# A change to a kernel

A Trainium2 kernel in raw Bass. Each change is traced through the code before it is run; then its result is given, and at the end why.

## The inputs

From the reference program:

~~~python
kernel_name = 'mk_perceiver_d2_seqx_r4_c86b9d'
~~~

The reference program's inputs, by name, type and shape:

~~~text
x: float32 [32, 64, 256]
ctx_768: float32 [32, 256, 192]
mask_BxS2_bk0: bool [32, 256]
L0_xattn_W_q: float32 [256, 512]
L0_xattn_W_k: float32 [192, 512]
L0_xattn_W_v: float32 [192, 512]
L0_xattn_W_o: float32 [512, 256]
L0_xattn_b_o: float32 [256]
L0_attn_wq: float32 [256, 256]
L0_attn_wk_a: float32 [64, 256]
L0_attn_wk_b: float32 [256, 64]
L0_attn_wv_a: float32 [64, 256]
L0_attn_wv_b: float32 [256, 64]
L0_attn_wo: float32 [256, 256]
L0_ffn_weight: float32 [256, 256]
L0_ffn_ln_gamma: float32 [256]
L0_ffn_ln_beta: float32 [256]
L1_xattn_Wq: float32 [256, 256]
L1_xattn_bq: float32 [256]
L1_xattn_Wk: float32 [256, 192]
L1_xattn_bk: float32 [256]
L1_xattn_Wv: float32 [256, 192]
L1_xattn_bv: float32 [256]
L1_xattn_Wo: float32 [256, 256]
L1_xattn_bo: float32 [256]
L1_attn_ln_scale: float32 [256]
L1_attn_ln_bias: float32 [256]
L1_attn_W_hidden: float32 [256, 1024]
L1_attn_b_hidden: float32 [1024]
L1_attn_W_qk: float32 [256, 128]
L1_attn_b_qk: float32 [128]
L1_attn_os_weight: float32 [2, 128]
L1_attn_os_bias: float32 [2, 128]
L1_attn_W_out: float32 [512, 256]
L1_attn_b_out: float32 [256]
L1_ffn_router_w: float32 [160, 256]
L1_ffn_expert_bias: float32 [160]
L1_ffn_w_gate: float32 [160, 128, 256]
L1_ffn_w_down: float32 [160, 256, 128]
L1_ffn_w_gate_shared: float32 [128, 256]
L1_ffn_w_down_shared: float32 [256, 128]
~~~

## The kernel

This version passes the check below. Parts that the changes do not touch are left out, as marked.

~~~python
from contextlib import ExitStack
from math import sqrt
import numpy as np
import concourse.bass as bass
from concourse import mybir
F32 = mybir.dt.float32
I32 = mybir.dt.int32
U32 = mybir.dt.uint32
U8 = mybir.dt.uint8
ALU = mybir.AluOpType
ACT = mybir.ActivationFunctionType
AX = mybir.AxisListType
P = 128
BATCHES, SEQ, DIM = 32, 64, 256
CTX, CDIM = 256, 192
TILES = BATCHES * SEQ // P
H0, D0 = 8, 64
H1, D1 = 16, 16
TOKENS = BATCHES * SEQ
EXPERTS, TOPK, INTER = 160, 8, 128
PAGE = 64
SLOTS = 32
DEEP = SLOTS // 8
PAIRS = TOKENS * TOPK
TURNS = -(-((PAIRS + EXPERTS * (PAGE - 1)) // PAGE) // SLOTS)
PAGES = SLOTS * TURNS
BLOCKS = PAGES // 2
DOUBLES = BLOCKS // 2
UNITS = DOUBLES // 2
AT_SP = 2
ROWS = PAGES * PAGE
CHUNKS = -(-PAGES // P)
PAGE_BITS = 9
NEAR = 4
WIDE = 272
NEG = -3.4028234663852886e38
# ... lines 37 to 56 left out
    "contexts_out": (29.86, 31.40, 34.26),
}
ORDER2 = {
    "keys_values": (-45.15, 141.55, 142.32, 155.65, 160.61, 161.37, 167.84, 168.99, 172.80),
    "stage_c": (108.02, 111.83, 120.60, 125.93, 126.69, 127.46, 128.22, 135.84, 137.36, 138.51, 143.46),
    "scores0": (171.27,),
    "softmax2": (182.32, 186.13, 210.14, 213.95),
    "softmax1": (178.13, 179.28, 188.04, 194.14),
    "softmax0": (177.37, 177.75, 201.76, 206.71),
    "softmax3": (183.85, 190.33, 195.66, 202.14),
    "mix": (212.81, 213.57, 216.24, 219.28, 221.57, 223.09, 224.24, 226.52, 229.19),
    "softmax4": (194.52, 198.33, 215.09, 217.76),
    "scores1": (188.42,),
    "softmax5": (196.80, 199.47, 200.99, 204.42),
    "softmax7": (203.66, 206.33, 211.66, 214.33),
    "softmax6": (204.04, 211.28, 220.81, 222.33),
    "stage_e": (236.05, 240.62, 251.29, 254.34, 257.01, 258.91, 263.86, 264.25, 266.53, 268.06, 268.82, 269.58, 272.25, 274.53, 276.06, 276.44, 277.20, 279.11, 281.01, 282.92, 284.44, 286.73, 291.30, 294.35, 298.54),
    "stage_f": (292.06, 293.59, 298.92, 300.82, 302.35, 303.49, 307.68, 314.16, 315.30, 317.21, 325.21, 340.83, 348.84, 349.22, 352.26, 367.89, 385.80, 386.56, 389.22, 398.37),
    "count_pages": (325.97,),
    "common_in": (946.29, 1045.74, 1096.80, 1115.47, 1132.62, 1150.91, 1185.96, 1220.64),
    "order_pages": (1195.49, 1222.54, 1474.02, 1489.26, 1585.67, 1718.65),
    "common_turn": (1114.71, 1125.00, 1137.95, 1168.44, 1182.91, 1207.30, 1249.98, 1287.70),
    "common_up": (1129.57, 1133.76, 1173.39, 1195.87, 1206.92, 1256.45, 1294.56, 1475.93),
    "common_down": (1177.58, 1185.20, 1219.87, 1315.89, 1465.26, 1482.79, 1570.81, 1675.21),
    "common_out": (1193.20, 1196.63, 1271.31, 1473.64, 1558.61, 1643.20, 1682.07, 1888.59),
}
class Chain:
    def __init__(self, nc, ctx, eng, name):
        self.eng, self.sem, self.n = eng, ctx.enter_context(nc.semaphore(name)), 0
    def link(self, ins):
        self.n += 1
        ins.then_inc(self.sem, 1)
        self.eng.wait_ge(self.sem, self.n)
    def reset(self):
        if self.n:
            self.eng.sem_clear(self.sem)
        self.n = 0
# ... lines 94 to 109 left out
def bc(ap, axis, n):
    shape = list(ap.shape)
    shape[axis] = n
    return ap.broadcast_to(shape)
def phase2_weights(a, sb):
    loads = []
    def const(dst, src):
        loads.append((dst, src))
    def weights(name, rows, cols, p=P):
        w = sb(name, [p, rows // p, cols])
        const(w[:, :, :], a[name].rearrange("(c p) n -> p c n", p=p))
        return w
    def spread(name, n):
        w = sb(name, [P, n])
        const(w[:, :], bc(a[name].rearrange("(a n) -> a n", a=1), 0, P))
        return w
    def column(name, n):
        w = sb(name, [P, n])
        const(w[:, :], a[name])
        return w
    wf = weights("wf", DIM, DIM)
    wqd, wod = weights("wqd", DIM, DIM), weights("wod", DIM, DIM)
    wka, wkb = weights("wka2", P, DIM), weights("wkb2", P, DIM)
    wva, wvb = weights("wva2", P, DIM), weights("wvb2", P, DIM)
    bqd, bkd, bvd = column("bqd", 2), column("bkd", 2), column("bvd", 2)
    bod = spread("bod", DIM)
    lns, lnb = spread("lns", DIM), spread("lnb", DIM)
    wh, bh, bg = weights("wh", DIM, 1024), spread("bh", 512), column("bg", 4)
    wqk, bqk = weights("wqk", DIM, P), column("bqk", 1)
    osw, osb = column("osw", 2), column("osb", 2)
    wout, bout = weights("wout", 512, DIM), spread("bout", DIM)
    wgs, wds = weights("wgs", DIM, P), weights("wds", P, DIM)
    wr, be = weights("wr", DIM, EXPERTS), spread("be", EXPERTS)
    tri, ones = weights("c_tri", P, P), weights("c_ones", P, P)
    owner = sb("owner", [P, EXPERTS])
    const(owner[:, :], bc(a["c_owner"], 0, P))
    page = column("c_page", CHUNKS)
    pairs = sb("pairs", [P, TILES * TOPK], U32)
    const(pairs[:, :], a["c_pairs"])
    half = sb("half", [P, 2 * D1])
    const(half[:, :], a["c_half"])
    tern = sb("tern", [P, 2, DIM])
    return (tern, wf, wqd, wod, wka, wkb, wva, wvb, bqd, bkd, bvd, bod, lns, lnb, wh, bh, bg, wqk, bqk, osw, osb, wout, bout,
            wgs, wds, wr, be, tri, ones, owner, page, pairs, half), loads
class Turns:
    def __init__(self, nc, sem, name, plan):
        self.name, self.plan = name, plan
        self.sem = {e: sem(f"{name}_{e}") for e in ("pe", "dve", "act", "pool")}
        self.per, self.at = plan.get(name, ({e: 0 for e in self.sem}, {}))
        self.n, self.seen = {}, {}
    def done(self, i, e, ins, event):
        n = self.n.setdefault(i, {k: 0 for k in self.sem})
        n[e] += 1
        assert self.at.get(event, (e, n[e])) == (e, n[e]) and not any(v[e] for k, v in self.n.items() if k > i), (self.name, event, i)
        self.seen[event] = (e, n[e])
        self.plan[self.name] = (n, self.seen)
        ins.then_inc(self.sem[e], 1)
    def wait(self, eng, events, i):
        if i >= 0:
            e, k = max(self.at.get(event, ("pe", 1)) for event in ([events] if isinstance(events, str) else events))
            eng.wait_ge(self.sem[e], i * self.per[e] + k)
# ... lines 171 to 180 left out
        else:
            first[4] += 1
            first[0] = max(first[0], first[2] + first[5][first[4]])
def later_keys(nc, a, G, D, bank, cT, kT, vv, weights, s_ctx):
    pe, act, sp = nc.tensor, nc.scalar, nc.sync
    wka, wkb, wva, wvb, bkd = weights
    def keys_values(i, banks_free=None):
        z = i % 2
        yield
        G.wait(sp, "v3", i - 2)
        sp.dma_start(cT[z][:, :, :], a["ctx2"][i]).then_inc(s_ctx[z], 16)
        yield
        pe.wait_ge(s_ctx[z], (i // 2 + 1) * 16)
        if i == 0:
            banks_free()
        for m in range(2):
            D.wait(pe, f"e{4 + m}", i - 1)
            pe.matmul(bank[m][:, :], wka[:, 0, m * P:(m + 1) * P], cT[z][:, 0, :], start=True, stop=False)
        yield
        for m in range(2):
            r = slice(64 * m, 64 * m + 64)
            G.done(i, "pe", pe.matmul(bank[m][:, :], wkb[r, 0, m * P:(m + 1) * P], cT[z][r, 1, :], start=False, stop=True), f"k{m}")
        for m in range(2):
            yield
            G.wait(act, f"k{m}", i)
            D.wait(act, "s1", i - 2)
            G.done(i, "act", act.activation(kT[z][:, m, :], bank[m][:, :], ACT.Identity, bias=bkd[:, m:m + 1]), f"k{m}e")
        yield
        for m in range(2):
            D.wait(pe, f"e{6 + m}", i - 1)
        for m in range(2):
            for t in range(2):
                q = 2 * m + t
                pe.matmul(bank[2 + m][:, t * DIM:(t + 1) * DIM], cT[z][:, 0, q * P:(q + 1) * P], wva[:, 0, :], start=(t == 0), stop=False,
                          skip_group_check=True)
        yield
        for t in range(2):
            for m in range(2):
                q, r = 2 * m + t, slice(64 * m, 64 * m + 64)
                G.done(i, "pe", pe.matmul(bank[2 + m][:, t * DIM:(t + 1) * DIM], cT[z][r, 1, q * P:(q + 1) * P], wvb[r, 0, :], start=False, stop=(t == 1),
                                          skip_group_check=True), f"v{q}")
        for m in range(2):
            yield
            G.wait(act, f"v{2 * m + 1}", i)
            D.wait(act, "pv", i - 2)
            G.done(i, "act", act.copy(vv[z][:, 2 * m:2 * m + 2, :], bank[2 + m][:, :].rearrange("p (c n) -> p c n", c=2)), f"v{m}e")
    return keys_values
def phase2(nc, a, turns, keys_values, routes, rings, sem, bank, X, XN, ident, small, dchain, pool_waits, resident, kT, vv, qs, qb, bg2, sc):
    tops, rates, spots, table, xs_d, xf_d = routes
    ex, pT, xw, slot_id, w, xgT, (hidden, h), s_rows, s_table, s_w = rings
    pe, dve, act, pool, sp = nc.tensor, nc.vector, nc.scalar, nc.gpsimd, nc.sync
    ph = ExitStack()
    with ph:
        def sb(name, shape, dt=F32):
            return ph.enter_context(nc.sbuf_tensor(name, shape, dt))
        def pair(name, shape, dt=F32):
            return [sb(f"{name}{z}", shape, dt) for z in range(2)]
# ... lines 238 to 248 left out
        sums = sb("sumsC", [P, 8, 2])
        rec = sb("recC", [P, 8, 2])
        recx = sb("recx", [P, 2, 2, P])
        recT = sb("recT", [P, 512])
        both = sb("bothC", [P, 512])
# ... lines 254 to 272 left out
        before = pair("before", [P, EXPERTS])
# ... lines 274 to 281 left out
        spot = sb("spot", [P, 2, EXPERTS])
# ... lines 283 to 311 left out
        for e in (pe, dve, pool):
            e.wait_ge(s_set, 11)
        dchain.reset()
        C, D, E, F, R, G, H = turns
        V, W, Y = (Count(nc, sem, n) for n in ("common_turn", "common_up", "common_down"))
        def halves(b):
            return b[:, 0:2 * P].rearrange("p (c n) -> p c n", c=2)
        def mean_var(S, i, st, x, name, scale=1.0, shift=1e-5):
            link(dve.bn_stats(st[:, 0:6], x))
            link(dve.bn_aggr(st[:, 6:8], st[:, 0:6]))
            S.done(i, "dve", dve.tensor_scalar(st[:, 8:9], st[:, 7:8], scale, shift, ALU.mult, ALU.add), name)
        def power(st):
            return pool.tensor_tensor(st[:, 9:10], st[:, 8:9], small[:, 0:1], ALU.pow)
        def stage_c(i):
            z = i % 2
            yield
            C.wait(pe, "qx", i - 1)
            D.wait(pe, "norm", i - 2)
            for c in range(2):
                last = pe.transpose(bank[4][:, c * P:(c + 1) * P], XN[:, i, c * P:(c + 1) * P], ident[:, :])
            C.done(i, "pe", last, "xqT")
# ... lines 333 to 399 left out
        def softmax(i, u):
# ... lines 401 to 405 left out
            yield
            D.wait(act, f"m{u}", i)
            D.wait(act, f"pT{u}", i - 1)
            D.wait(act, f"rec{m}", i - 1)
            for b in range(2):
                last = act.activation(ex[:, u, 256 * b:256 * b + 256], bank[hp][:, 256 * b:256 * b + 256], ACT.Exp,
                                      bias=nm[:, u, b:b + 1], accum_out=sums[:, u, b:b + 1])
# ... lines 413 to 415 left out
            if u >= 2:
                D.wait(pe, f"pT{u - 2}e", i)
            elif u == 0:
                D.wait(pe, "norm", i - 1)
                C.wait(pe, "qx", min(i + 1, TILES - 1))
            else:
                H.wait(pe, "x4", i - 1)
# ... lines 423 to 425 left out
            yield
            eng, en, copy = (dve, "dve", dve.tensor_copy) if u == 6 else (act, "act", act.copy)
            D.wait(eng, f"pT{u}", i)
            D.wait(eng, "pv", i - 1)
            D.done(i, en, copy(pT[:, u, :], bk[:, :]), f"pT{u}e")
        def mix(i):
            z = i % 2
            for m in range(2):
                yield
                D.wait(dve, [f"e{4 * m + u}" for u in range(4)], i)
                D.wait(dve, f"recx{m}", i - 1)
                D.done(i, "dve", dve.reciprocal(rec[:, 4 * m:4 * m + 4, :], sums[:, 4 * m:4 * m + 4, :]), f"rec{m}")
                yield
                D.wait(pool, f"rec{m}", i)
                D.wait(pool, "recT", i - 1)
                for b in range(2):
                    src = bc(rec[:, 4 * m:4 * m + 4, b:b + 1], 2, 2 * D1)
                    last = pool.tensor_tensor(recx[:, m, b, :].rearrange("p (u n) -> p u n", u=4), src,
                                              bc(half[:, :].rearrange("p (o n) -> p o n", o=1), 1, 4), ALU.mult)
                D.done(i, "pool", last, f"recx{m}")
            yield
            D.wait(pe, ("recx0", "recx1"), i)
            D.wait(pe, "pT7e", i)
            for m in range(2):
                for b in range(2):
                    last = pe.transpose(bank[5][:, (2 * m + b) * P:(2 * m + b + 1) * P], recx[:, m, b, :], ident[:, :])
            D.done(i, "pe", last, "recT")
            yield
            D.wait(pe, "pT6e", i)
            D.wait(pe, ("pT0e", "pT1e", "pT2e", "pT3e", "pT4e", "pT5e", "pT7e"), i)
            for m in range(2):
                for b in range(2):
                    at = (2 * m + b) * P
                    for kc in range(2):
                        q = 2 * b + kc
                        for hp in range(4):
                            u = 4 * m + hp
                            last = pe.matmul(bank[4][32 * hp:32 * hp + 32, at:at + P], vv[z][:, q, 32 * u:32 * u + 32],
                                             pT[:, u, q * P:(q + 1) * P], start=(kc == 0), stop=(kc == 1))
            D.done(i, "pe", last, "pv")
            yield
            D.wait(act, "recT", i)
            D.wait(act, "norm", i - 1)
            D.done(i, "act", act.copy(recT[:, :], bank[5][:, :]), "recTe")
            yield
            D.wait(dve, "pv", i)
            D.wait(dve, "recTe", i)
            D.done(i, "dve", dve.tensor_tensor(both[:, :], bank[4][:, :], recT[:, :], ALU.mult), "norm")
            D.wait(dve, "norm", i)
            D.wait(dve, "yp", i - 1)
            parts = both[:, :].rearrange("p (m b h t) -> p m b h t", m=2, b=2, h=2)
            for m in range(2):
                last = dve.tensor_tensor(oT[:, m, :].rearrange("p (b t) -> p b t", b=2), parts[:, m, :, 0, :], parts[:, m, :, 1, :], ALU.add)
            D.done(i, "dve", last, "ot")
            yield
            D.wait(pe, "ot", i)
            D.wait(pe, "recTe", i)
            for c in range(2):
                last = pe.matmul(bank[5][:, 0:DIM], oT[:, c, :], wod[:, c, :], start=(c == 0), stop=(c == 1))
            D.done(i, "pe", last, "yp")
        def stage_e(j):
            z = j % 2
            yield
            D.wait(dve, "yp", j)
            C.wait(dve, "xb", j)
            H.wait(dve, "xc", j - 1)
            H.wait(dve, "xbE", j - 1)
# ... lines 493 to 519 left out
            E.done(j, "act", act.copy(xTE[:, :, :], halves(bank[6])), "xT")
            yield
            E.wait(pe, "xT", j)
            R.wait(pe, "spot", j - 1)
            for c in range(2):
                last = pe.matmul(bank[7][:, 0:P], wqk[:, c, :], xTE[:, c, :], start=(c == 0), stop=(c == 1))
            E.done(j, "pe", last, "qk")
# ... lines 527 to 624 left out
        def grow(j):
            R.wait(pool, "spot", j)
            R.wait(pool, "ids", j - 1)
            pool.tensor_scalar(grown[:, 0, :], need[:, :], float(PAGE), None, ALU.mult)
            step(pool.tensor_tensor(grown[:, 1, :], more[:, :], fresh[:, 1, :], ALU.mult))
            pool.tensor_tensor(room[:, :], room[:, :], grown[:, 0, :], ALU.add)
            pool.tensor_tensor(lift[:, :], lift[:, :], grown[:, 0, :], ALU.add)
            R.done(j, "pool", pool.tensor_tensor(origin[:, :], origin[:, :], grown[:, 1, :], ALU.add), "grown")
        def stage_f(j):
# ... lines 634 to 653 left out
            yield
            F.wait(act, "lge", j)
            F.wait(act, "sel", j - 1)
            F.done(j, "act", act.activation(ez[:, :], lg[:, :], ACT.Exp, scale=-1.0), "ez")
# ... lines 658 to 661 left out
            link(dve.match_replace(out=ez[:, :], in_to_replace=top[:, :], in_values=rates[:, j, :], imm_value=1.0))
            R.wait(dve, "rank", j - 1)
            R.wait(dve, "before", j - 1)
            F.done(j, "dve", dve.tensor_scalar(sel[:, :], ez[:, :], 0.0, None, ALU.is_gt), "sel")
            yield
            F.wait(pool, "sel", j)
            R.wait(pool, "rank", j - 1)
            R.done(j, "pool", pool.tensor_tensor(before[z][:, :], before[1 - z][:, :], sel[:, :], ALU.add), "before")
            yield
            F.wait(pe, "sel", j)
            F.wait(pe, "lge", j)
            R.wait(pe, "before", j - 1)
            rank, after = bank[7][:, 0:EXPERTS], bank[7][:, 256:256 + EXPERTS]
            pe.matmul(rank, tri[:, 0, :], sel[:, :], start=True, stop=False)
            pe.matmul(rank, ones[:, 0, :], before[1 - z][:, :], start=False, stop=True)
            yield
            R.wait(pe, "before", j)
            R.done(j, "pe", pe.matmul(after, ones[:, 0, :], before[z][:, :], start=True, stop=True), "rank")
            yield
            R.wait(dve, "rank", j)
            R.wait(dve, "grown", j - 1)
            dve.tensor_copy(ends[z][:, 0:1], ends[1 - z][:, EXPERTS:EXPERTS + 1])
# ... lines 684 to 692 left out
            yield
            R.wait(dve, "spot", j)
            link(dve.tensor_tensor(spot[:, 0, :], spot[:, 0, :], spot[:, 1, :], ALU.add))
            link(dve.tensor_tensor(spots[:, j, :], spot[:, 0, :], sel[:, :], ALU.mult))
# ... lines 697 to 709 left out
            if j == TILES - 1:
                R.done(j, "pool", pool.memset(grown[:, 0, 0:1], 0.0), "grown")
        def count_pages(j):
            yield
            few, many = P * TOPK * j // PAGE, (P * TOPK * (j + 1) + EXPERTS * (PAGE - 1)) // PAGE
            unsure = [c for c in range(CHUNKS) if P * (c + 1) > few and P * c < many]
            for n, c in enumerate(unsure):
                last = dve.scalar_tensor_tensor(out=(late[:, :], spot[:, 0, :])[n % 2], in0=ends[j % 2][:, 1:], scalar=page[:, c:c + 1],
                                                in1=owner[:, :] if j < TILES - 1 else ones_e[:, :], op0=ALU.is_le, op1=ALU.mult, accum_out=counts[:, c, j:j + 1])
                if n % 2 and c < unsure[-1]:
                    link(last)
            R.done(j, "dve", last, "counted")
            R.wait(dve, "counted", j)
        def order_pages():
            ranks, onehot = expert, [buf[:, 0:PAGES] for buf in (th[:, :], hid[:, :], og[:, :], gt[:, :, :].rearrange("p c n -> p (c n)"))]
            numbers, row, junk = recT[:, 0:PAGES], gu[:, :, :].rearrange("p c n -> p (c n)")[:, 0:PAGES], [buf[:, 0:PAGES] for buf in (both[:, :], qk[:, :, :].rearrange("p c n -> p (c n)"))]
            words = [buf.bitcast(I32)[0:1, 0:PAGES] for buf in (recT[:, :], both[:, :], th[:, :])]
            yield
            D.wait(sp, "norm", TILES - 1)
            sp.dma_start(numbers, bc(a["c_pages"], 0, P)).then_inc(s_ids, 16)
            yield
            R.wait(dve, "counted", TILES - 1)
# ... lines 732 to 734 left out
            pe.wait_ge(s_sort, 1)
            R.wait(pe, "spot", TILES - 1)
            for c in range(CHUNKS):
                last = pe.matmul(bank[7][:, c * P:(c + 1) * P], bc(keys[:, 0, c:c + 1], 1, P), ident[:, :], start=True, stop=True)
            last.then_inc(s_pages, 1)
            yield
            dve.wait_ge(s_pages, 1)
            dve.wait_ge(s_ids, 16)
            D.wait(dve, "ot", TILES - 1)
            link(dve.scalar_tensor_tensor(out=row, in0=bank[7][:, 0:PAGES], scalar=float(1 << PAGE_BITS), in1=numbers, op0=ALU.mult, op1=ALU.add))
            for c in range(CHUNKS):
                last = dve.scalar_tensor_tensor(out=junk[c % 2], in0=row, scalar=keys[:, 1, c:c + 1], in1=bc(ones_e[:, 0:1], 1, PAGES), op0=ALU.is_lt, op1=ALU.mult,
# ... lines 747 to 770 left out
            last.then_inc(s_table, 1)
        def common_in():
            for n in range(TILES // 2):
                yield
                if n == 0:
                    D.wait(sp, [f"pT{u}" for u in range(8)], TILES - 1)
                V.wait(sp, "pe", n - 3)
                for z in range(2):
                    sp.wait_ge(s_xf[z], (n + 1) * 16)
                sp.dma_start(ex[:, 5 + n % 3, :].rearrange("p (g n) -> p g n", g=2), xf_d.rearrange("(q g p) n -> q p g n", g=2, p=P)[n]).then_inc(s_common[n % 3], 16)
        def common_turn():
            for n in range(TILES // 2):
                yield
# ... lines 784 to 794 left out
        def common_up():
            for n in range(TILES // 2):
                yield
                V.wait(pe, "act", n)
                W.wait(pe, "act", n - 2)
                for c in range(2):
                    last = pe.matmul(bank[2 + n % 2][:, 0:DIM], wgs[:, c, :], ex[:, n % 2, c * DIM:(c + 1) * DIM], start=(c == 0), stop=(c == 1))
                W.done("pe", last)
                W.wait(act, "pe", n)
                Y.wait(act, "pe", n - 2)
                W.done("act", act.activation(ex[:, 4, n % 2 * DIM:n % 2 * DIM + DIM], bank[2 + n % 2][:, 0:DIM], ACT.Silu))
        def common_down():
            for n in range(TILES // 2):
                yield
                if n == 0:
                    D.wait(pe, "norm", TILES - 1)
                    H.wait(pe, "x4", TILES - 1)
                    E.wait(pe, "x5", TILES - 1)
                W.wait(pe, "act", n)
                Y.wait(pe, "dve", n - 3)
                for z in range(2):
                    at = n % 2 * DIM + z * P
                    last = pe.matmul(bank[4 + n % 3][:, z * DIM:(z + 1) * DIM], ex[:, 4, at:at + P], wds[:, 0, :], start=True, stop=True)
                Y.done("pe", last)
        def common_out():
            for n in range(TILES // 2):
                yield
                Y.wait(dve, "pe", n)
                Y.done("dve", dve.tensor_tensor(X[:, 2 * n:2 * n + 2, :], bank[4 + n % 3][:, :].rearrange("p (g n) -> p g n", g=2), X[:, 2 * n:2 * n + 2, :], ALU.add))
# ... lines 824 to 833 left out
        def settled(eng):
            last = TILES // 2 - 1
            if eng is not dve:
                eng.wait_ge(s_table, 2)
                Y.wait(eng, "dve", last)
            if eng is not act:
                V.wait(eng, "act", last)
                W.wait(eng, "act", last)
            if eng is not pe:
                Y.wait(eng, "pe", last)
            R.wait(eng, "grown", TILES - 1)
        act.wait_ge(s_table, 1)
        E.wait(act, "yo", TILES - 1)
        for eng in (sp, pe, dve):
# ... lines 848 to 850 left out
    def __init__(self, nc, sem, name):
        self.sem = {e: sem(f"{name}_{e}") for e in ("pe", "dve", "act")}
    def done(self, e, ins):
        ins.then_inc(self.sem[e], 1)
    def wait(self, eng, e, b):
        if b >= 0:
            eng.wait_ge(self.sem[e], b + 1)
def load_numbers(nc, engine, words, m, n):
    return nc.values_load_multi_w_load_instructions(words[0:1, 8 * m:8 * m + n], engines=[engine])[1]
def load_weights(queue, a, which, slots, s):
    for expert, slot in zip(which, slots):
        queue.dma_start(slot, a["wexp"][bass.ds(expert, 1)].rearrange("a p n -> (a p) n"), bounds_check="skip_entire_dma").then_inc(s, 16)
def experts(nc, a, sem, bank, ident, table, xs_d, y_d, X, tops, rates, spots, wts, spare, rings, dchain, settled, out):
    pe, dve, act, pool, sp = nc.tensor, nc.vector, nc.scalar, nc.gpsimd, nc.sync
    UP, FLIP, DOWN, WEIGHED, EARLY = 2, 4, 5, 12, 3
    GATED = range(2, 7)
    FETCHED, RESULTS, HELD, RING_W = 16, 6, 4, 2 * DEEP
    ex, pT, xw, slot_id, w, xgT, (hidden, h), s_rows, s_table, s_w = rings
    ph = ExitStack()
    with ph:
        xg = ph.enter_context(nc.sbuf_tensor("xg", [P, FETCHED, 2, WIDE], F32))
        y = ph.enter_context(nc.sbuf_tensor("y", [P, RESULTS, 2, DIM], F32))
        zw = ph.enter_context(nc.sbuf_tensor("zw", [P, TILES, TOPK], F32))
        total = ph.enter_context(nc.sbuf_tensor("total", [P, 4, TILES], F32))
        junk = ph.enter_context(nc.sbuf_tensor("junk", [P, 2, EXPERTS], F32))
# ... lines 876 to 881 left out
        T, U, V, D = (Count(nc, sem, n) for n in ("turn", "up", "flip", "down"))
        sums = "ddp" * 5 + "p"
# ... lines 884 to 887 left out
        def fetch(queue, d, page, which=range(4)):
            gone = d - FETCHED
            if gone >= 0:
                queue.wait_ge(s_y[gone % RESULTS], (gone // RESULTS + 1) * 32)
                T.wait(queue, "pe", gone)
            for k in which:
                half, g = k % 2, k // 2
                queue.dma_start(xg[half * PAGE:(half + 1) * PAGE, d % FETCHED, g, :], pages[bass.ds(page[k], 1)].rearrange("a p n -> (a p) n")).then_inc(s_g[d % FETCHED], 16)
        def rows_sp(m):
            if m in GATED:
                d = 2 * (m - 2)
                sp.wait_ge(s_w[d % RING_W], (d // RING_W + 1) * 64)
            page = load_numbers(nc, mybir.EngineType.SP, table[1], m, 4 if 0 < m < EARLY else 8)
            fetch(sp, 2 * m, page, range(4 if m < EARLY else 3))
            if m == 0 or m >= EARLY:
                fetch(sp, 2 * m + 1, page[4:], range(4 if m == 0 else 3))
        def rows_act(m):
            fetch(act, 2 * m + 1, load_numbers(nc, mybir.EngineType.Activation, table[1], m, 8)[4:])
        def row_act(d):
            if d % 2 == 0:
                asked[:] = load_numbers(nc, mybir.EngineType.Activation, table[1], d // 2, 8)
            fetch(act, d, asked[d % 2 * 4:d % 2 * 4 + 4], [3])
        def load(d):
            if d % 2 == 0:
                wanted[:] = load_numbers(nc, mybir.EngineType.Activation, table[0], d // 2, 8)
            D.wait(act, "pe", d - RING_W)
            at = d % RING_W * 4
            load_weights(act, a, wanted[d % 2 * 4:d % 2 * 4 + 4], w[at:at + 4], s_w[d % RING_W])
        def turn(d):
            bk = bank[d % 2]
            pe.wait_ge(s_g[d % FETCHED], (d // FETCHED + 1) * 64)
            T.wait(pe, "dve", d - 2)
            for c in range(2):
                for g in range(2):
                    last = pe.transpose(bk[:, (2 * c + g) * P:(2 * c + g + 1) * P], xg[:, d % FETCHED, g, c * P:(c + 1) * P], ident[:, :])
            T.done("pe", last)
            T.wait(dve, "pe", d)
            U.wait(dve, "pe", d - HELD)
            T.done("dve", dve.tensor_copy(xgT[d % HELD], bk[:, :]))
# ... lines 927 to 941 left out
        def flip(d):
            bk = bank[4 + d % 2]
            U.wait(pe, "act", d)
            V.wait(pe, "dve", d - 2)
            for g in range(2):
                last = pe.transpose(bk[:, g * P:(g + 1) * P], hiddens[d % HELD][:, g * P:(g + 1) * P], ident[:, :])
            V.done("pe", last)
            V.wait(dve, "pe", d)
            D.wait(dve, "pe", d - HELD)
            V.done("dve", dve.tensor_copy(hs[d % HELD], bk[:, 0:DIM]))
# ... lines 952 to 989 left out
        def spread(n):
            if n == 0:
                act.wait_ge(s_wts, 1)
                D.wait(act, "pe", DOUBLES - 1)
            t, k = diags[n // TOPK], n % TOPK
            act.activation(diag[n], ident[:, :], ACT.Copy, scale=wts[:, t, k:k + 1]).then_inc(s_diag, 1)
# ... lines 996 to 1025 left out
        RING = len(g)
# ... lines 1027 to 1089 left out
        for t in range(TILES):
# ... lines 1091 to 1093 left out
            elif sums[t] == "p":
                act.wait_ge(s_mix, n + 1)
                act.copy(X[:, t, :], bank[n % 4][:, 0:DIM]).then_inc(s_copy, 1)
                act.wait_ge(s_copy, n + 1)
            else:
# ... lines 1099 to 1103 left out
    def load(group, name, shape, dst, src):
        buf = sb(name, shape)
        groups[group].append((dst(buf), src))
        return buf
# ... lines 1108 to 1130 left out
def phase1(nc, a, plan, keys_values, sem, bank, X, XN, ident, head, small, dchain, resident, loads, prepared, sc, amaxes, xs_d):
    pe, dve, act, pool, sp = nc.tensor, nc.vector, nc.scalar, nc.gpsimd, nc.sync
    ph = ExitStack()
    with ph:
        def sb(name, shape, dt=F32):
            return ph.enter_context(nc.sbuf_tensor(name, shape, dt))
        def pair(name, shape, dt=F32):
            return [sb(f"{name}{z}", shape, dt) for z in range(2)]
# ... lines 1139 to 1141 left out
        qs, qb, bg2, both = prepared
# ... lines 1143 to 1145 left out
        cT = pair("cT1", [P, 2, 512])
        kT = pair("kTA", [P, 4, 512])
# ... lines 1148 to 1156 left out
        nm, sums, rec = sb("nm", [P, H0]), sb("sums", [P, H0]), sb("rec", [P, H0])
# ... lines 1158 to 1171 left out
        recx = sb("recxB", [P, 2, 4, 2, D1])
        recT = sb("recTB", [P, DIM])
# ... lines 1174 to 1178 left out
        s_ctx = [sem(f"s_ctx1{z}") for z in range(2)]
# ... lines 1180 to 1184 left out
        def fetch(queue, group):
            for dst, src in groups[group]:
                queue.dma_start(dst, src).then_inc(s_group[group], 16)
        def fetched(eng, group):
            eng.wait_ge(s_group[group], 16 * len(groups[group]))
# ... lines 1190 to 1200 left out
        K, Q, A, N, B = (Turns(nc, sem, n, plan) for n in ("K", "Q", "A", "N", "B"))
        def mean_var(S, i, st, x, name, scale=1.0, shift=1e-5):
            link(dve.bn_stats(st[:, 0:6], x))
            link(dve.bn_aggr(st[:, 6:8], st[:, 0:6]))
            S.done(i, "dve", dve.tensor_scalar(st[:, 8:9], st[:, 7:8], scale, shift, ALU.mult, ALU.add), name)
        def power(st):
            return pool.tensor_tensor(st[:, 9:10], st[:, 8:9], small[:, 0:1], ALU.pow)
        def keys(i):
            z = i % 2
            yield
            K.wait(sp, "k3", i - 2)
            sp.dma_start(cT[z][:, :, :], a["ctx2"][i]).then_inc(s_ctx[z], 16)
            if i == 0:
                fetch(sp, "k")
# ... lines 1215 to 1238 left out
        def keys_out(i):
            z = i % 2
            for m in range(4):
                yield
                K.wait(act, f"k{m}", i)
                A.wait(act, "s1", i - 2)
                K.done(i, "act", act.copy(kT[z][:, m, :], bank[m][:, :]), f"k{m}e")
# ... lines 1246 to 1276 left out
        def contexts_out(i):
            for q in range(3):
                yield
                eng, en, copy = ((act, "act", act.copy), (dve, "dve", dve.tensor_copy))[q % 2]
                N.wait(eng, ("c0", "c1", "cx")[q], i)
                N.wait(eng, "o", i - 1)
                N.done(i, en, copy(cx[:, q, :], bank[q][:, :]), f"c{q}e")
# ... lines 1284 to 1333 left out
        def unit(i, j):
# ... lines 1335 to 1349 left out
            A.wait(act, f"t{j}", i)
            N.wait(act, "rec", i - 1)
            for n in range(2):
                h = 4 * (j // 2) + 2 * n + j % 2
# ... lines 1354 to 1391 left out
        def gather(i):
# ... lines 1393 to 1421 left out
            N.wait(dve, "o", i)
            N.wait(dve, "rec", i)
            N.wait(dve, "oT", i - 1)
            for g in range(2):
# ... lines 1426 to 1435 left out
            N.wait(act, "oT", i)
            N.wait(act, "yp", i - 1)
            N.done(i, "act", act.copy(oT[:, :, :], bank[5][:, :].rearrange("p (m n) -> p m n", m=4)), "oTe")
            yield
# ... lines 1440 to 1445 left out
            yield
            N.wait(dve, "yp", i)
            Q.wait(dve, "xb", i)
            N.done(i, "dve", dve.tensor_tensor(x1[z][:, :], bank[5][:, 0:DIM], xb[z][:, :], ALU.add), "x1")
        def latent(i):
# ... lines 1451 to 1462 left out
            B.wait(pe, "xn", i)
            B.wait(pe, "ot", i - 1)
            for c in range(2):
                last = pe.transpose(bank[6][:, c * P:(c + 1) * P], xnB[:, c * P:(c + 1) * P], ident[:, :])
# ... lines 1467 to 1512 left out
            B.wait(dve, "v", i)
            B.wait(dve, "pv", i - 1)
            for h in range(2):
                r = slice(64 * h, 64 * h + 64)
# ... lines 1517 to 1519 left out
        def half(i, f):
# ... lines 1521 to 1556 left out
            B.wait(act, f"pT{f}", i)
            B.wait(act, "pv", i - 1)
            B.done(i, "act", act.copy(pTB[:, 4 * f:4 * f + 4, :], bank[6 + f][:, :].rearrange("p (n q) -> p n q", n=4)), f"pT{f}e")
        def project(i):
# ... lines 1561 to 1564 left out
            yield
            B.wait(pool, "rec", i)
            B.wait(pool, "recT", i - 1)
            for m in range(2):
                last = pool.tensor_copy(recx[:, m, :, :, :], bc(recB[:, :, 2 * m:2 * m + 2].rearrange("p c (h o) -> p c h o", o=1), 3, D1))
# ... lines 1570 to 1579 left out
            B.done(i, "pe", last, "pv")
            B.wait(pe, "recx", i)
            for m in range(2):
                last = pe.transpose(bank[7][:, m * P:(m + 1) * P], recx[:, m, :, :, :].rearrange("p c h d -> p (c h d)"), ident[:, :])
            B.done(i, "pe", last, "recT")
            yield
            B.wait(act, "recT", i)
            B.wait(act, "ot", i - 1)
            B.done(i, "act", act.copy(recT[:, :], bank[7][:, 0:DIM]), "recTe")
            yield
            B.wait(dve, "pv", i)
            B.wait(dve, "recTe", i)
            B.wait(dve, "yp", i - 1)
            B.done(i, "dve", dve.tensor_tensor(oTB[:, :, :].rearrange("p m n -> p (m n)"), bank[6][:, 0:DIM], recT[:, :], ALU.mult), "ot")
            yield
            B.wait(pe, "ot", i)
            B.wait(pe, "recTe", i)
            for c in range(2):
                last = pe.matmul(bank[7][:, 0:DIM], oTB[:, c, :], wos[:, c, :], start=(c == 0), stop=(c == 1))
            B.done(i, "pe", last, "yp")
            yield
            B.wait(dve, "yp", i)
            B.done(i, "dve", dve.tensor_tensor(X[:, i, :], bank[7][:, 0:DIM], x1[z][:, :], ALU.add), "x2")
            B.wait(dve, "x2", i)
# ... lines 1604 to 1613 left out
        def clearing():
            for i in range(TILES):
                yield
                if i == 0:
                    act.wait_ge(s_setup, 5)
                act.dma_start(spaces[i], bc(zeros[:, :].rearrange("p (q m) -> p q m", q=1), 1, ROWS // TOKENS)).then_inc(s_clear, 16)
# ... lines 1620 to 1671 left out
        def banks_free():
            A.wait(pe, "t3", TILES - 1)
            for q in range(3):
                N.wait(pe, f"c{q}e", TILES - 1)
# ... lines 1676 to 1687 left out
def program(nc, a, out, plan):
    ctx = ExitStack()
    with ctx:
        dve, pool = nc.vector, nc.gpsimd
        def sb(name, shape, dt=F32):
            return ctx.enter_context(nc.sbuf_tensor(name, shape, dt))
        bank = [ctx.enter_context(nc.psum_tensor(f"bank{k}", [P, 512], F32)) for k in range(8)]
        def sem(name):
            return ctx.enter_context(nc.semaphore(name))
        X = sb("X", [P, TILES, DIM])
        XN = sb("XN", [P, TILES, DIM])
# ... lines 1699 to 1705 left out
        xs_d = nc.dram_tensor("xs_d", (ROWS, WIDE), F32, kind="Internal").ap()
        xf_d = nc.dram_tensor("xf_d", (TOKENS, DIM), F32, kind="Internal").ap()
        y_d = nc.dram_tensor("y_d", (PAIRS, DIM), F32, kind="Internal").ap()
        resident, loads = phase2_weights(a, sb)
        sc = sb("sc", [P, 8])
        prepared = (sb("qs", [P, 2]), sb("qb", [P, 2, 2]), sb("bg2", [P, 4]), sb("both", [P, 2, P]))
        turns = [Turns(nc, sem, n, plan) for n in "CDEFRGH"]
        cT, kT, vv = [sb("cT20", [P, 2, 512])], [sb("kTC0", [P, 2, 512])], [sb("vvC0", [P, 4, DIM])]
        keys_values = later_keys(nc, a, turns[5], turns[1], bank, cT, kT, vv, resident[4:8] + resident[9:10], [sem(f"s_ctx2{z}") for z in range(2)])
        phase1(nc, a, plan, keys_values, sem, bank, X, XN, ident, head, small, dchain, resident, loads, prepared, sc, amaxes, xs_d)
        cT.append(sb("cT21", [P, 2, 512]))
        kT.append(sb("kTC1", [P, 2, 512]))
# ... lines 1718 to 1721 left out
        ex, pT = sb("ex", [P, 8, 512]), sb("pTC", [P, 8, 512])
# ... lines 1723 to 1734 left out
        rings = (ex, pT, xw, slot_id, w, xgT, (hidden, h), [sem(f"s_rows_stored{z}") for z in range(2)], sem("s_table"), [sem(f"s_w{z}") for z in range(8)])
        settled = phase2(nc, a, turns, keys_values, (tops, rates, spots, table, xs_d, xf_d), rings, sem, bank, X, XN, ident, small, dchain, pool_waits, resident,
                         kT, vv, *prepared[0:3], sc)
        experts(nc, a, sem, bank, ident, table, xs_d, y_d, X, tops, rates, spots, wts, spare, rings, dchain, settled, out)
# ... lines 1739 to 1775 left out
def kernel(**inputs):
    import concourse.bacc as bacc
    from concourse.bass_utils import run_bass_kernel_spmd
    arrays = lay_out(inputs)
    plan = {}
    for _ in range(2):
        nc = bacc.Bacc("TRN2", target_bir_lowering=False, num_devices=1)
        a = {n: nc.dram_tensor(f"in_{n}", v.shape, mybir.dt.from_np(v.dtype), kind="ExternalInput").ap() for n, v in arrays.items()}
        out = nc.dram_tensor("out", (TOKENS, DIM), F32, kind="ExternalOutput").ap()
        program(nc, a, out, plan)
    r = run_bass_kernel_spmd(nc, [{f"in_{n}": v for n, v in arrays.items()}], core_ids=[0])
    return r.results[0]["out"].reshape(BATCHES, SEQ, DIM)
~~~

## The check

Each version is built for the chip and then run in the instruction-level simulator with its race detector on. The run must end, and the outputs must be finite and agree with the reference within bounds. A version can fail by a data race, a semaphore race, a deadlock, NaN or inf, wrong values, a read of memory that it has not written, or a refusal by the build. The simulator fills memory that was never written with NaN and refuses most reads of bytes that still belong to an earlier tile. The race detector takes semaphore waits and drains, with what follows from them, as order. Queue order serves between TensorE's matmuls and transposes, except in the row-tile case below; on another engine it does not order a compute instruction's write after an earlier compute instruction's read, whatever the distance. It also counts as data races, when nothing orders them, two engines on one PSUM bank and 32-partition quadrant, reads included; two matmuls from different row tiles of one tiling mode into one bank and quadrant; and two Pool instructions in which different Q7 cores both read or both write the same 16 partitions, the cores being counted from each operand's start partition. A wait on an engine's compute instruction covers its earlier compute instructions. Most reads of SBUF or PSUM bytes last written under another tensor's name are refused, padding included.

## Change 1, to the kernel above

~~~diff
--- before.py
+++ after.py
@@ -181,7 +181,7 @@
         else:
             first[4] += 1
             first[0] = max(first[0], first[2] + first[5][first[4]])
-def later_keys(nc, a, G, D, bank, cT, kT, vv, weights, s_ctx):
+def later_keys(nc, a, G, D, M, bank, cT, kT, vv, weights, s_ctx):
     pe, act, sp = nc.tensor, nc.scalar, nc.sync
     wka, wkb, wva, wvb, bkd = weights
     def keys_values(i, banks_free=None):
@@ -222,7 +222,7 @@
         for m in range(2):
             yield
             G.wait(act, f"v{2 * m + 1}", i)
-            D.wait(act, "pv", i - 2)
+            M.wait(act, "pv", i - 2)
             G.done(i, "act", act.copy(vv[z][:, 2 * m:2 * m + 2, :], bank[2 + m][:, :].rearrange("p (c n) -> p c n", c=2)), f"v{m}e")
     return keys_values
 def phase2(nc, a, turns, keys_values, routes, rings, sem, bank, X, XN, ident, small, dchain, pool_waits, resident, kT, vv, qs, qb, bg2, sc):
@@ -312,8 +312,9 @@
         for e in (pe, dve, pool):
             e.wait_ge(s_set, 11)
         dchain.reset()
-        C, D, E, F, R, G, H = turns
+        C, D, E, F, R, G, H, M = turns
         V, W, Y = (Count(nc, sem, n) for n in ("common_turn", "common_up", "common_down"))
+        LAST = range(TILES - 2, TILES)
         def halves(b):
             return b[:, 0:2 * P].rearrange("p (c n) -> p c n", c=2)
         def mean_var(S, i, st, x, name, scale=1.0, shift=1e-5):
@@ -326,7 +327,7 @@
             z = i % 2
             yield
             C.wait(pe, "qx", i - 1)
-            D.wait(pe, "norm", i - 2)
+            M.wait(pe, "norm", i - 2)
             for c in range(2):
                 last = pe.transpose(bank[4][:, c * P:(c + 1) * P], XN[:, i, c * P:(c + 1) * P], ident[:, :])
             C.done(i, "pe", last, "xqT")
@@ -406,7 +407,7 @@
             yield
             D.wait(act, f"m{u}", i)
             D.wait(act, f"pT{u}", i - 1)
-            D.wait(act, f"rec{m}", i - 1)
+            M.wait(act, f"rec{m}", i - 1)
             for b in range(2):
                 last = act.activation(ex[:, u, 256 * b:256 * b + 256], bank[hp][:, 256 * b:256 * b + 256], ACT.Exp,
                                       bias=nm[:, u, b:b + 1], accum_out=sums[:, u, b:b + 1])
@@ -416,7 +417,7 @@
             if u >= 2:
                 D.wait(pe, f"pT{u - 2}e", i)
             elif u == 0:
-                D.wait(pe, "norm", i - 1)
+                M.wait(pe, "norm", i - 1)
                 C.wait(pe, "qx", min(i + 1, TILES - 1))
             else:
                 H.wait(pe, "x4", i - 1)
@@ -426,30 +427,30 @@
             yield
             eng, en, copy = (dve, "dve", dve.tensor_copy) if u == 6 else (act, "act", act.copy)
             D.wait(eng, f"pT{u}", i)
-            D.wait(eng, "pv", i - 1)
+            M.wait(eng, "pv", i - 1)
             D.done(i, en, copy(pT[:, u, :], bk[:, :]), f"pT{u}e")
         def mix(i):
             z = i % 2
             for m in range(2):
                 yield
                 D.wait(dve, [f"e{4 * m + u}" for u in range(4)], i)
-                D.wait(dve, f"recx{m}", i - 1)
-                D.done(i, "dve", dve.reciprocal(rec[:, 4 * m:4 * m + 4, :], sums[:, 4 * m:4 * m + 4, :]), f"rec{m}")
+                M.wait(dve, f"recx{m}", i - 1)
+                M.done(i, "dve", dve.reciprocal(rec[:, 4 * m:4 * m + 4, :], sums[:, 4 * m:4 * m + 4, :]), f"rec{m}")
                 yield
-                D.wait(pool, f"rec{m}", i)
-                D.wait(pool, "recT", i - 1)
+                M.wait(pool, f"rec{m}", i)
+                M.wait(pool, "recT", i - 1)
                 for b in range(2):
                     src = bc(rec[:, 4 * m:4 * m + 4, b:b + 1], 2, 2 * D1)
                     last = pool.tensor_tensor(recx[:, m, b, :].rearrange("p (u n) -> p u n", u=4), src,
                                               bc(half[:, :].rearrange("p (o n) -> p o n", o=1), 1, 4), ALU.mult)
-                D.done(i, "pool", last, f"recx{m}")
-            yield
-            D.wait(pe, ("recx0", "recx1"), i)
+                M.done(i, "pool", last, f"recx{m}")
+            yield
+            M.wait(pe, ("recx0", "recx1"), i)
             D.wait(pe, "pT7e", i)
             for m in range(2):
                 for b in range(2):
                     last = pe.transpose(bank[5][:, (2 * m + b) * P:(2 * m + b + 1) * P], recx[:, m, b, :], ident[:, :])
-            D.done(i, "pe", last, "recT")
+            M.done(i, "pe", last, "recT")
             yield
             D.wait(pe, "pT6e", i)
             D.wait(pe, ("pT0e", "pT1e", "pT2e", "pT3e", "pT4e", "pT5e", "pT7e"), i)
@@ -462,31 +463,31 @@
                             u = 4 * m + hp
                             last = pe.matmul(bank[4][32 * hp:32 * hp + 32, at:at + P], vv[z][:, q, 32 * u:32 * u + 32],
                                              pT[:, u, q * P:(q + 1) * P], start=(kc == 0), stop=(kc == 1))
-            D.done(i, "pe", last, "pv")
-            yield
-            D.wait(act, "recT", i)
-            D.wait(act, "norm", i - 1)
-            D.done(i, "act", act.copy(recT[:, :], bank[5][:, :]), "recTe")
-            yield
-            D.wait(dve, "pv", i)
-            D.wait(dve, "recTe", i)
-            D.done(i, "dve", dve.tensor_tensor(both[:, :], bank[4][:, :], recT[:, :], ALU.mult), "norm")
-            D.wait(dve, "norm", i)
-            D.wait(dve, "yp", i - 1)
+            M.done(i, "pe", last, "pv")
+            yield
+            M.wait(act, "recT", i)
+            M.wait(act, "norm", i - 1)
+            M.done(i, "act", act.copy(recT[:, :], bank[5][:, :]), "recTe")
+            yield
+            M.wait(dve, "pv", i)
+            M.wait(dve, "recTe", i)
+            M.done(i, "dve", dve.tensor_tensor(both[:, :], bank[4][:, :], recT[:, :], ALU.mult), "norm")
+            M.wait(dve, "norm", i)
+            M.wait(dve, "yp", i - 1)
             parts = both[:, :].rearrange("p (m b h t) -> p m b h t", m=2, b=2, h=2)
             for m in range(2):
                 last = dve.tensor_tensor(oT[:, m, :].rearrange("p (b t) -> p b t", b=2), parts[:, m, :, 0, :], parts[:, m, :, 1, :], ALU.add)
-            D.done(i, "dve", last, "ot")
-            yield
-            D.wait(pe, "ot", i)
-            D.wait(pe, "recTe", i)
+            M.done(i, "dve", last, "ot")
+            yield
+            M.wait(pe, "ot", i)
+            M.wait(pe, "recTe", i)
             for c in range(2):
                 last = pe.matmul(bank[5][:, 0:DIM], oT[:, c, :], wod[:, c, :], start=(c == 0), stop=(c == 1))
-            D.done(i, "pe", last, "yp")
+            M.done(i, "pe", last, "yp")
         def stage_e(j):
             z = j % 2
             yield
-            D.wait(dve, "yp", j)
+            M.wait(dve, "yp", j)
             C.wait(dve, "xb", j)
             H.wait(dve, "xc", j - 1)
             H.wait(dve, "xbE", j - 1)
@@ -520,7 +521,10 @@
             E.done(j, "act", act.copy(xTE[:, :, :], halves(bank[6])), "xT")
             yield
             E.wait(pe, "xT", j)
-            R.wait(pe, "spot", j - 1)
+            if j - 1 in LAST:
+                F.wait(pe, "lge", j - 1)
+            else:
+                R.wait(pe, "spot", j - 1)
             for c in range(2):
                 last = pe.matmul(bank[7][:, 0:P], wqk[:, c, :], xTE[:, c, :], start=(c == 0), stop=(c == 1))
             E.done(j, "pe", last, "qk")
@@ -671,7 +675,13 @@
             F.wait(pe, "sel", j)
             F.wait(pe, "lge", j)
             R.wait(pe, "before", j - 1)
-            rank, after = bank[7][:, 0:EXPERTS], bank[7][:, 256:256 + EXPERTS]
+            if j in LAST:
+                rank, after = (bank[b][:, 256:256 + EXPERTS] for b in (2, 3))
+                for u in (6, 7):
+                    D.wait(pe, f"e{u}", TILES - 1)
+                R.wait(pe, "spot", j - 1)
+            else:
+                rank, after = bank[7][:, 0:EXPERTS], bank[7][:, 256:256 + EXPERTS]
             pe.matmul(rank, tri[:, 0, :], sel[:, :], start=True, stop=False)
             pe.matmul(rank, ones[:, 0, :], before[1 - z][:, :], start=False, stop=True)
             yield
@@ -725,7 +735,7 @@
             numbers, row, junk = recT[:, 0:PAGES], gu[:, :, :].rearrange("p c n -> p (c n)")[:, 0:PAGES], [buf[:, 0:PAGES] for buf in (both[:, :], qk[:, :, :].rearrange("p c n -> p (c n)"))]
             words = [buf.bitcast(I32)[0:1, 0:PAGES] for buf in (recT[:, :], both[:, :], th[:, :])]
             yield
-            D.wait(sp, "norm", TILES - 1)
+            M.wait(sp, "norm", TILES - 1)
             sp.dma_start(numbers, bc(a["c_pages"], 0, P)).then_inc(s_ids, 16)
             yield
             R.wait(dve, "counted", TILES - 1)
@@ -740,7 +750,7 @@
             yield
             dve.wait_ge(s_pages, 1)
             dve.wait_ge(s_ids, 16)
-            D.wait(dve, "ot", TILES - 1)
+            M.wait(dve, "ot", TILES - 1)
             link(dve.scalar_tensor_tensor(out=row, in0=bank[7][:, 0:PAGES], scalar=float(1 << PAGE_BITS), in1=numbers, op0=ALU.mult, op1=ALU.add))
             for c in range(CHUNKS):
                 last = dve.scalar_tensor_tensor(out=junk[c % 2], in0=row, scalar=keys[:, 1, c:c + 1], in1=bc(ones_e[:, 0:1], 1, PAGES), op0=ALU.is_lt, op1=ALU.mult,
@@ -807,7 +817,7 @@
             for n in range(TILES // 2):
                 yield
                 if n == 0:
-                    D.wait(pe, "norm", TILES - 1)
+                    M.wait(pe, "norm", TILES - 1)
                     H.wait(pe, "x4", TILES - 1)
                     E.wait(pe, "x5", TILES - 1)
                 W.wait(pe, "act", n)
@@ -1709,9 +1719,9 @@
         resident, loads = phase2_weights(a, sb)
         sc = sb("sc", [P, 8])
         prepared = (sb("qs", [P, 2]), sb("qb", [P, 2, 2]), sb("bg2", [P, 4]), sb("both", [P, 2, P]))
-        turns = [Turns(nc, sem, n, plan) for n in "CDEFRGH"]
+        turns = [Turns(nc, sem, n, plan) for n in "CDEFRGHM"]
         cT, kT, vv = [sb("cT20", [P, 2, 512])], [sb("kTC0", [P, 2, 512])], [sb("vvC0", [P, 4, DIM])]
-        keys_values = later_keys(nc, a, turns[5], turns[1], bank, cT, kT, vv, resident[4:8] + resident[9:10], [sem(f"s_ctx2{z}") for z in range(2)])
+        keys_values = later_keys(nc, a, turns[5], turns[1], turns[7], bank, cT, kT, vv, resident[4:8] + resident[9:10], [sem(f"s_ctx2{z}") for z in range(2)])
         phase1(nc, a, plan, keys_values, sem, bank, X, XN, ident, head, small, dchain, resident, loads, prepared, sc, amaxes, xs_d)
         cT.append(sb("cT21", [P, 2, 512]))
         kT.append(sb("kTC1", [P, 2, 512]))
~~~

### Trace

1. Hunks in order.
 - `later_keys` gains a parameter `M`. The `vv` evacuation waits `M "pv"` in place of `D "pv"`.
 - `phase2` unpacks eight `Turns` and defines `LAST = range(TILES - 2, TILES)`.
 - `stage_c`: `norm` goes to M (bank 4).
 - `softmax`: `rec{m}`, `norm` and `pv` go to M (`sums`, `pT`, bank 4).
 - `mix`: `rec`, `recx`, `recT`, `pv`, `recTe`, `norm`, `ot` and `yp` are counted in M; `e*` and `pT*e` stay in D.
 - `stage_e`: `yp` goes to M. The PE wait before `qk` into bank 7 becomes `F "lge"` when `j - 1` is in `LAST`.
 - `stage_f`: for `j in LAST`, `rank, after` move from bank 7 to columns 256:416 of banks 2 and 3, with waits on `D e6`, `D e7` at the last tile and `R spot` of `j - 1`.
 - `order_pages` and `common_down`: `norm` and `ot` go to M.
 - `program`: names "CDEFRGHM", and `turns[7]` is passed on.

2. Are the M counts consistent? `Turns` makes four semaphores per name, each incremented by one engine. M receives per tile: dve `rec0`, `rec1`, `norm`, `ot`; pool `recx0`, `recx1`; pe `recT`, `pv`, `yp`; act `recTe`. With dve having 4 per tile, `norm` of tile 0 is value 3 if `rec0`, `rec1` come first, and of tile 15 it is 15*4+3 = 63. `plan` is filled in the first of the two builds, and the values hold in the second. The assertion in `done` asks that no later tile's event on that engine has been issued. The issue order is unchanged, and M's events are a subset of D's old ones, so what held for the union holds for each part.

3. Does a stale `D.wait` on a moved event remain? A stale one would silently take the default `("pe", 1)`. The printed D waits name `e*`, `s1`, `m*`, `pT*`, `pT*e`; none is moved. `common_in` waits `pT{u}`, still in D. Left-out lines cannot be checked, but each visible moved name has its hunk.

4. Does the split lose an order? A wait on M's `norm` is a wait on the same dve instruction as before, and a wait covers that engine's earlier instructions. `M.wait(dve, "norm", i)` before the `oT` adds still stands between the write of `both` and its reads. The tuple in `M.wait(pe, ("recx0", "recx1"), i)` is one engine's, so `max` takes the later. Four more semaphores is a small growth.

5. Is the index of M right? `"CDEFRGHM"[7]` is M, `[5]` is G, `[1]` is D, and `C, D, E, F, R, G, H, M = turns` agrees.

6. `stage_e(15)`: j-1 = 14 is in `LAST`, so PE waits `lge` of 14 before writing bank 7. Could dve still be reading rank 13 in bank 7? `stage_e(14)` has j-1 = 13, outside `LAST`, and waits `R spot 13` on PE earlier. Rank 14 is not in bank 7 any more. The wait is earlier than the old one, so it cannot create a new cycle. `order_pages` writes bank 7 after `R.wait(pe, "spot", TILES - 1)`. Bank 7 is in order.

7. `stage_f(14)`: PE waits `e6` and `e7` of tile 15 before rank goes to bank 2. Does that deadlock? If `common_in`'s first time, 946, comes after softmax of tile 15 (`pT` waits at about 182 to 220 plus 15 periods), the period is near 50. Scores of tile 15 on PE then fall near 938 and rank 14 after 1000. The `e6` producers are ahead of it. Banks 2 and 3 are read last for scores by those two exponentials if hp is u % 4, as `4 * m + hp` in `mix` indicates. Columns 256 to 416 fit in 512. No cycle shows.

8. Within banks 2 and 3: rank is two adjacent PE matmuls, start then accumulate, in one segment, so no other `start=True` falls between. `after` is a single matmul. The values survive a later clear, since only bits are cleared.

9. For j = 15, `R.wait(pe, "spot", 14)` orders the rewrite after dve's reads of rank 14. That pair is closed.

10. Who else uses banks 2 and 3 at the end? `common_up`: `pe.matmul(bank[2 + n % 2][:, 0:DIM], wgs...)`, then the ACT `Silu` reads the same bank. n = 0 and n = 1 take banks 2 and 3. Columns 0:256 are disjoint from 256:416, but a collision is per bank and quadrant: the Trainium skill's PSUM page says a different address in the same bank and quadrant still collides, reads included. All 128 partitions are used by both.

11. Is dve's read of rank 15 (after `R.wait(dve, "rank", j)`) ordered before `common_up` n = 0? The PE waits there are `V.wait(pe, "act", n)` and `W.wait(pe, "act", n - 2)`; the second is void for n = 0 and 1. V's act comes from `common_turn` (partly left out), fed by `s_common`, fed by `common_in`. That waits `pT{u}` of tile 15 and `s_xf` of the first tiles. All of those precede the rank of tile 15; none is `spot` 15.

12. Does PE otherwise wait on `spot` 15 in time? The printed PE wait is in `order_pages`, whose first segment is at 1195 and whose PE segment is later still; `common_up` n = 0 and 1 sit at 1129 and 1133. `common_down` starts at 1177 and waits `norm`, `x4`, `x5`. `R.wait(pe, "before", 15)` is on pool, ahead of rank's end. So on the printed lines dve's read of banks 2 and 3 for tile 15 has no semaphore path to PE's `common_up` writes.

13. And the mirror? If `common_up` n = 0 were issued before rank 15, with no ACT instruction that PE waits for in between, the ACT Silu read of bank 2 would be unordered with PE's rank write: `stage_f` waits no W. Near a period of 50, rank 15 is around 1060, before 1129, so step 11's direction applies. Either order may leave a pair. In the old code bank 7 was not shared with `common_up`, so no such wait was needed there; no hunk touches `common_up` or `common_turn`.

14. Weighing: the M split is a consistent renaming. The fault is the moved rank of tile 15 in banks 2 and 3, shared with `common_up` and separated only by columns. The left-out part of `common_turn` could hold a covering wait, but nothing printed suggests one. Forecast: the race detector reports a PSUM bank conflict, dve against PE (or ACT against DVE or PE), on bank 2 or 3 in the last tile.

Verdict before the run: it fails with a data race (chance of passing: 27 in 100).

### Result

The version failed with a data race.

~~~text
PsumBankConflict: PSUM bank conflict (core 0): PE WRITE(bank2) and the earlier Activation READ(bank2) both use PSUM bank 2, partitions 0-31, and nothing orders them: the earlier instruction is Activation instruction #1208 and engine PE is only synchronized with Activation instructions through #1207.
Prior Instruction I-14923 : ACT Activation wait:S[common_up_pe]>=1 out=[dt.float32@ex_set+2048:[[4096, 128], [1, 256]]] in=[dt.float32@bank2_set:[[512, 128], [1, 256]], 0, 1, 0] func=ActivationFunctionType.Silu  update:S[common_up_act]++1
Current Instruction I-14968 :  PE Matmult wait:S[R_dve]>=40 out=[dt.float32@bank2_set+256:[[512, 128], [1, 160]]] in=[dt.float32@sel_set:[[160, 128], [1, 160]], dt.float32@c_tri_set:[[128, 128], [1, 128]]] start_tensor_calc=True stop_tensor_calc=False tile_size=(128, 128) tile_position=(0, 0) 
~~~

## Trying a fix

Steps 10 and 13 name the shared banks and the missing W wait, but step 13 puts the order the other way. The message's Activation read is `common_up` n = 0 (`common_up_pe` >= 1); its PE write is `rank`. That write waits `R_dve` >= 40; with whole counts per tile only 13*3 + 1 fits, so it is tile 14. Disjoint columns still share bank 2, and `stage_f` waits no W. The line `for b in (2, 3)` set it off. The same slip covers `after` in bank 3 and the later pairs with dve's reads. Waits alone are awkward: `common_up` may fall between the rank and `after` segments, where waiting for `spot` would block PE. A repair can separate the banks: both ranks in bank 3, as bank 7 held them, and `common_up` in bank 2, waiting on the previous Silu.

~~~diff
--- before.py
+++ after.py
@@ -677,5 +677,5 @@
             R.wait(pe, "before", j - 1)
             if j in LAST:
-                rank, after = (bank[b][:, 256:256 + EXPERTS] for b in (2, 3))
+                rank, after = bank[3][:, 0:EXPERTS], bank[3][:, 256:256 + EXPERTS]
                 for u in (6, 7):
                     D.wait(pe, f"e{u}", TILES - 1)
@@ -807,11 +807,11 @@
                 yield
                 V.wait(pe, "act", n)
-                W.wait(pe, "act", n - 2)
+                W.wait(pe, "act", n - 1)
                 for c in range(2):
-                    last = pe.matmul(bank[2 + n % 2][:, 0:DIM], wgs[:, c, :], ex[:, n % 2, c * DIM:(c + 1) * DIM], start=(c == 0), stop=(c == 1))
+                    last = pe.matmul(bank[2][:, 0:DIM], wgs[:, c, :], ex[:, n % 2, c * DIM:(c + 1) * DIM], start=(c == 0), stop=(c == 1))
                 W.done("pe", last)
                 W.wait(act, "pe", n)
                 Y.wait(act, "pe", n - 2)
-                W.done("act", act.activation(ex[:, 4, n % 2 * DIM:n % 2 * DIM + DIM], bank[2 + n % 2][:, 0:DIM], ACT.Silu))
+                W.done("act", act.activation(ex[:, 4, n % 2 * DIM:n % 2 * DIM + DIM], bank[2][:, 0:DIM], ACT.Silu))
         def common_down():
             for n in range(TILES // 2):
~~~

`common_up` keeps bank 2 and each matmul pair waits for the Silu issued just before it, so no cycle arises. Bank 3 holds only the late ranks after `e7` of tile 15; `spot` 14 frees it for tile 15, and `order_pages` makes PE wait `spot` 15 before the experts start. The remaining risk is a left-out user of bank 3, likely only in `common_turn`, or an order that the old `spot` wait before `qk` supplied. A pass is more likely. Chance of passing: 77 in 100.

The patched version deadlocked.

~~~text
DeadlockException: Deadlock detected!
simulate(): machine quiescent with 15 timeline(s) still parked — deadlock:
  Core 0: PE waits for ACT, ACT waits for PE.
  Core 0: PE is stuck at I-15338 (Matmult, kernel.py:811): common_up_act (Sem200) is 5 and must be >= 6. ACT I-15315 (Activation, kernel.py:815) would add 1, but ACT is stuck at it; 2 more instructions would add to it.
  Core 0: ACT is stuck at I-15315 (Activation, kernel.py:815): common_down_pe (Sem201) is 3 and must be >= 4. PE I-15346 (Matmult, kernel.py:827) would add 1, but comes 4 instructions after I-15338, where PE is stuck; 4 more instructions would add to it.
  Core 0: PL is stuck at I-18558 (DMACopy, kernel.py:979): down_dve (Sem238) is 0 and must be >= 1. DVE I-18556 (TensorCopy, kernel.py:975) would add 1, but comes 48 instructions after I-15352, where DVE is stuck; 103 more instructions would add to it.
[cut]
~~~

### A second try, on top of the first

The bank conflict no longer shows; the first patch fell short by taking away `common_up`'s second bank. PE stands in n = 6, where `n - 1` asks `common_up_act` >= 6, the Silu of n = 5. That Silu waits `Y.wait(act, "pe", n - 2)`, `common_down_pe` >= 4, from `common_down` n = 3, four instructions after PE's place. `ORDER2` gives it: `common_up` n = 6 at 1294.56, `common_down` n = 3 at 1315.89. PE counted 5 before, so n = 1 to 5 passed. The repair can give n = 6 a bank other than 2, and n = 7 needs only the Silu of n = 5. Bank 3 serves once dve has read rank 15. `spot` is R's first dve event (40 = 3 * 13 + 1), so it precedes `counted`, which dve awaits at 1222.54: emitted before n = 6.

~~~diff
--- before.py
+++ after.py
@@ -807,11 +807,15 @@
                 yield
                 V.wait(pe, "act", n)
-                W.wait(pe, "act", n - 1)
+                late = n >= TILES // 2 - 2
+                bk = bank[2 + (n + 1) % 2] if late else bank[2]
+                W.wait(pe, "act", n - 2 if late else n - 1)
+                if late:
+                    R.wait(pe, "spot", TILES - 1)
                 for c in range(2):
-                    last = pe.matmul(bank[2][:, 0:DIM], wgs[:, c, :], ex[:, n % 2, c * DIM:(c + 1) * DIM], start=(c == 0), stop=(c == 1))
+                    last = pe.matmul(bk[:, 0:DIM], wgs[:, c, :], ex[:, n % 2, c * DIM:(c + 1) * DIM], start=(c == 0), stop=(c == 1))
                 W.done("pe", last)
                 W.wait(act, "pe", n)
                 Y.wait(act, "pe", n - 2)
-                W.done("act", act.activation(ex[:, 4, n % 2 * DIM:n % 2 * DIM + DIM], bank[2][:, 0:DIM], ACT.Silu))
+                W.done("act", act.activation(ex[:, 4, n % 2 * DIM:n % 2 * DIM + DIM], bk[:, 0:DIM], ACT.Silu))
         def common_down():
             for n in range(TILES // 2):
~~~

n = 6 writes bank 3 after `spot` 15 and needs only the Silu of n = 4, so PE reaches `common_down` n = 3 and frees ACT. n = 7 returns to bank 2 behind the Silu of n = 5. The new wait could block if `spot` 15 were emitted after n = 6, which the `counted` wait speaks against. A race after the old stopping point, hidden by the deadlock, stays possible; a pass is more likely. Chance of passing: 82 in 100.

The patched version passed the check.

The pass confirms that the two faults reported are gone; the patched version was not run on a chip. The patch cures them, on a guess at left-out lines about the weaving and `common_turn`'s banks. It gives up `common_up`'s second bank for n = 1 to 5, and n = 6 waits for `spot` 15. With the ranks out of bank 2, that bank no longer calls for the `e6` wait. The first forecast's "so no cycle arises" is false: n = 6 deadlocked.

## Why change 1 failed

The deciding rule is in the check's text and the Trainium skill's PSUM page: two engines on one bank and quadrant collide, disjoint columns and reads included. In the starting kernel rank stood in bank 7, away from `common_up`. If the two overlap in hardware, that page gives status 1004 and wrong reads.

The deadlock follows from in-order queues: an engine must not wait for an increment that itself needs a later instruction of that same engine.

The trace in hindsight. Step 10 decided it: `common_up` and the moved rank share banks 2 and 3, and disjoint columns do not help. Step 13 named the reported kind of pair, Silu's read against PE's rank write, though for tile 15, then set it aside.

Step 13 is false at "rank 15 is around 1060, before 1129, so step 11's direction applies": the `common_up` Silu of n = 0 precedes even tile 14's rank. Step 14's "the moved rank of tile 15" and "in the last tile" are false for the reported pair, which belongs to tile 14.

The period near 50 in steps 7 and 13 was a guess, since the weaving is left out. Steps 11, 12 and 14 leaned on the left-out `common_turn`. No message confirms the dve read against `common_up`'s write; in the patched version that pair remains possible only in bank 3, where n = 6 waits for `spot` 15.

To carry over. When a matmul output moves to another PSUM bank, list every engine that uses that bank and quadrant, at any columns, and find what orders each pair of engines in the order in which the code issues them; where that order is not known, look in both instead of estimating which stage comes first. Before tightening a wait, follow what its producer waits for, back to the waiting engine's own queue.
